# A change to a kernel

A Trainium2 kernel in raw Bass. Each change is traced through the code before it is run; then its result is given, and at the end why.

## The inputs

The reference program's inputs, by name, type and shape:

~~~text
x: float32 [4096, 128]
adj: float32 [4096, 4096]
L0_gnn_kernel: float32 [128, 128]
L0_gnn_bias: float32 [128]
L0_gnn_beta: float32 [4096]
L1_gnn_H_v: float32 [128, 1]
L2_gnn_W: float32 [128, 256]
L2_gnn_b: float32 [128]
L3_gnn_Wq: float32 [128, 128]
L3_gnn_bq: float32 [128]
L3_gnn_Wk: float32 [128, 128]
L3_gnn_bk: float32 [128]
L3_gnn_Wv: float32 [128, 128]
L3_gnn_bv: float32 [128]
L3_gnn_Ws: float32 [128, 128]
L3_gnn_bs: float32 [128]
L3_gnn_Wb: float32 [384, 1]
~~~

## The kernel

This version passes the check below. Parts that the changes do not touch are left out, as marked.

~~~python
from contextlib import ExitStack
import numpy as np
import concourse.bass as bass
from concourse import mybir
F32 = mybir.dt.float32
BF16 = mybir.dt.bfloat16
F16 = mybir.dt.float16
I32 = mybir.dt.int32
ALU = mybir.AluOpType
ACT = mybir.ActivationFunctionType
AX = mybir.AxisListType
P = 128
N = 4096
T = N // P
NB = 8
BW = N // NB
TB = BW // P
NQ = 4
MQ = T // NQ
SEEN = 2 * NQ
H = 4
C = P // H
NC = N // P
QC = 4
QW = QC * P
HALF = QC // 2
NP = N // QW
QUADS = T * NP
NBUF = 6
NBUF2 = 4
STEPS = -(-QUADS // NBUF)
BEHIND = 2 * (NBUF - 1)
FLAT = QUADS + 2 * NBUF
ZERO_ROW = NB * P * T * TB
DB = 3
DT = DB * TB
FIXED = (T - DT) // NBUF2 - 1
# ... lines 38 to 48 left out
def build(nc, x, adj_rows, k0, b0, beta, hv, w2, b2, wq, bq, wkvs, bkvs, wb, out, h1_table, h2_table, kv_table,
          adj_table, mask_table):
    ctx = ExitStack()
    with ctx:
        def sb(name, shape, dt=F32):
            return ctx.enter_context(nc.sbuf_tensor(name, shape, dt))
        def sem(name):
            return ctx.enter_context(nc.semaphore(name))
# ... lines 57 to 65 left out
        zeros = sb("zeros", [P, P])
# ... lines 67 to 77 left out
        h_t = sb("h_t", [P, TB, P + 1])
# ... lines 79 to 100 left out
        stage = sb("stage", [P, NBUF, QC], I32)
        adj_stage = sb("adj_stage", [P, 2, QC], I32)
        node_flat = sb("node_flat", [P, FLAT * QC], I32)
        posi = sb("posi", [P, TB, T], I32)
        sloti = sb("sloti", [P, TB, T], I32)
# ... lines 106 to 112 left out
        ends = sb("ends", [P, T + 1])
        bounds = sb("bounds", [P, T + 1], I32)
# ... lines 115 to 117 left out
        stepsi = sb("stepsi", [P, 2], I32)
# ... lines 119 to 124 left out
        quad_tile = sb("quad_tile", [P, 3 * P], I32)
        quad_first = sb("quad_first", [P, 3 * P])
        cap = sb("cap", [P, 3 * P])
# ... lines 128 to 133 stand in the diff
        half_sum = work[:, 16384:18432].rearrange("p (m n) -> p m n", m=MQ // 2)
        quarter_sum = work[:, 18432:19456].rearrange("p (m n) -> p m n", m=MQ // 4)
        hbeta = work[:, 19456:19968].rearrange("p (t f) -> p t f", t=TB)
        upd = work[:, 22528:23040].rearrange("p (t f) -> p t f", t=TB)
        inv = work[:, 23040:23044]
        ag = work[:, 29568:30592].rearrange("p (h c n) -> p h c n", h=4, c=HALF)
# ... lines 140 to 142 left out
        ac = work[:, 0:3072].rearrange("p (b c n) -> p b c n", b=NBUF, c=QC)
        hg1 = work[:, 3072:6168].rearrange("p (b c f) -> p b c f", b=NBUF, c=QC)
        hg2 = work[:, 2048:4096].rearrange("p (b c f) -> p b c f", b=NBUF2, c=QC)
        kvg = work[:, 0:6144].rearrange("p (b c f) -> p b c f", b=NBUF, c=QC)
        neg = work[:, 6168:6680]
        lgT = work[:, 6680:7704].rearrange("p (b c n) -> p b c n", b=2, c=QC)
        e = work[:, 8704:12800].rearrange("p (b h m) -> p b h m", b=2, h=H)
        e1 = e[:, :, 0, :]
        eT = work[:, 12800:14848].rearrange("p (c h n) -> p c h n", c=QC, h=H)
        kT = work[:, 14848:15360]
        ring2 = work[:, 4112:4112 + 4 * 4096].rearrange("p (q m n) -> p q m n", q=NQ, m=MQ)
# ... lines 154 to 174 left out
        slot_seen = sem("slot_seen")
# ... lines 176 to 181 left out
        list_read = sem("list_read")
        link_i = sem("link_i")
        link_t = sem("link_t")
        link_l = sem("link_l")
# ... lines 186 to 192 stand in the diff
        first_staged = sem("first_staged")
        staged2 = sem("staged2")
        ag_full = [sem(f"ag_full{h}") for h in range(4)]
        ag_stored = [sem(f"ag_stored{h}") for h in range(4)]
# ... lines 197 to 199 left out
        row_stored = [sem(f"row_stored{b}") for b in range(TB)]
# ... lines 201 to 247 left out
        post_done = {k: sem(f"post_done{k}") for k in (1, 2, 3)}
# ... lines 249 to 251 left out
        slot_full = [sem(f"slot_full{q}") for q in range(NQ)]
        slot_used = [sem(f"slot_used{q}") for q in range(NQ)]
        slot_summed = [sem(f"slot_summed{q}") for q in range(NQ)]
        agg_done = sem("agg_done")
# ... lines 256 to 259 left out
        primed = [flag_ready, flag_ready, slot_seen, agg_out, up_used, up_done, deg_done, place_read,
                  list_read, list_read, list_done, list_done, kT_done, kT_out, s_done, s_read,
# ... lines 262 to 273 left out
        def wait(eng, s, value):
            if isinstance(value, int) and value <= 0:
                return
            eng.wait_ge(s, value)
        def settle(eng):
            eng.nop(nofuse=True)
        def each_tile(eng, body, n=T):
            for b in range(TB):
                body(b, b)
            with eng.Fori(1, n // TB) as i:
                for b in range(TB):
                    body(TB * i + b, b)
        def overlapped(eng, head, tail, lead=1, n=T):
            for t in range(lead):
                head(t, t)
            for b in range(TB):
                head(b + lead, (b + lead) % TB)
                tail(b, b)
            with eng.Fori(1, n // TB - 1) as i:
                for b in range(TB):
                    head(TB * i + b + lead, (b + lead) % TB)
                    tail(TB * i + b, b)
            for b in range(TB):
                if b + lead < TB:
                    head(n - TB + b + lead, b + lead)
                tail(n - TB + b, b)
        def rows_stored(eng, k, t, b):
            wait(eng, row_stored[b], 4 * T * (k - 1) + 4 * (t - b))
        def wide_row(v):
            return v.rearrange("p (a f) -> p a f", a=1).to_broadcast([P, FT, P])
# ... lines 304 to 309 left out
        def turns_of(eng):
            return eng.value_load(stepsi[0:1, 0:1], min_val=1, max_val=STEPS)
        def each_quad(eng, body, last=None):
            last = turns_of(eng) if last is None else last
            with eng.Fori(0, last) as i:
                for b in range(NBUF):
                    body(Quad(i, b))
            return last
        def sparse_quads(eng, body, beside=None, between=None):
# ... lines 319 to 325 left out
            last = eng.value_load(stepsi[0:1, 1:2], min_val=FIXED + 1, max_val=MOST2)
            with eng.Fori(FIXED, last) as i:
                for b in range(NBUF2):
                    body(Quad(i, b, NBUF2))
            return last
        def first_sparse(eng):
            return eng.value_load(bounds[0:1, DT:DT + 1], min_val=DT, max_val=DT * NP)
# ... lines 333 to 337 left out
        def adj_loaded(eng, k, g, turns=None):
            parts = {1: 2, 2: 1, 3: 3}[k]
            copied = 16 if k != 2 and g.b < NBUF - 1 else 0
            done = 32 * loads_of_layer_1(g, turns) - copied if k == 3 else 0
            eng.wait_ge(ac_full[k][g.b], 16 * parts * (g.turn + 1) - copied + done)
        def nodes_gathered(eng, k, g, turns=None):
            done = 16 * QC * loads_of_layer_1(g, turns) if k == 3 else 0
            eng.wait_ge(hg_full[k][g.b], 16 * QC * (g.turn + 1) + done)
        def quad_value(eng, table, q, most):
            return eng.value_load(table[0:1, bass.ds(q, 1)], min_val=0, max_val=most)
        class Link:
            def __init__(self, dve, s, per, turn=0):
                self.dve, self.s, self.per, self.base, self.n = dve, s, per, per * turn, 0
            def __call__(self, ins):
                self.n += 1
                assert self.n <= self.per
                ins.then_inc(self.s, 1)
                self.dve.wait_ge(self.s, self.base + self.n)
                settle(self.dve)
            def end(self):
                assert self.n == self.per, self.n
        def adj_block(nb, q):
            return adj_rows[bass.ds(nb * (P * T * TB), P * T * TB), :].rearrange(
                "(p m t) n -> p m (t n)", p=P, m=T)[:, q * MQ:(q + 1) * MQ, :]
        @block.sync
        def _(sp):
            block_rows = adj_block
# ... lines 365 to 367 left out
            for q in range(2):
                sp.dma_start(ring[:, q, :, :], block_rows(0, q)).then_inc(slot_full[q], 16)
            for dst, src in ((k0_sb[:, :], k0), (w2_sb[:, :, :], w2.rearrange("(a f) o -> f a o", a=2)),
                             (hv_bc[:, :], hv.rearrange("f a -> a f").to_broadcast([P, P])),
                             (beta_sb[:, :], beta.rearrange("(t p) -> p t", p=P)),
                             (wq_sb[:, :], wq), (bq_sb[:, :], bq.rearrange("(p a) -> p a", a=1)),
                             (b0_bc[:, :], b0.rearrange("(a f) -> a f", a=1).to_broadcast([P, P])),
                             (b2_bc[:, :], b2.rearrange("(a f) -> a f", a=1).to_broadcast([P, P])),
                             (wb_bc[:, :], wb.rearrange("f a -> a f").to_broadcast([P, 3 * P]))):
                with nc.allow_non_contiguous_dma(reason="small constants"):
                    sp.dma_start(dst, src).then_inc(ld, 16)
            for j, (w, b) in enumerate(zip(wkvs, bkvs)):
                sp.dma_start(wkvs_sb[:, j * P:(j + 1) * P], w).then_inc(ld, 16)
                sp.dma_start(bkvs_bc[:, j * P:(j + 1) * P],
# ... lines 382 to 402 stand in the diff
                        sp.wait_ge(ready, TB * i + b + 1)
                        rows = table[0:N, :].rearrange("(p m) f -> p m f", p=P)[:, bass.ds(TB * i + b, 1), :]
                        got = h_sb[:, TB * i + b, :] if k == 2 else row[:, b, :]
                        sp.dma_start(rows.rearrange("p m f -> p (m f)"), got).then_inc(row_stored[b], 16)
            def adj_read(eng, k, q):
                if k == 3:
                    eng.wait_ge(s_read, H * q + 1)
                else:
                    s, n = {1: (lgT_ready, 1), 2: (pv_done[2], 2)}[k]
                    eng.wait_ge(s, q + n)
            def load_adj(k):
                begin = first_sparse(sp) if k == 2 else 0
                bufs = BUFS[k]
                def load_index(g):
                    sp.dma_start(stage[:, g.b, :], node_flat[:, bass.ds(QC * g.q, QC)]).then_inc(ac_full[k][g.b], 16)
                def load(g):
                    q, b = g.q + begin, g.b
                    if k == 3:
                        t = quad_value(sp, quad_tile, q, T)
                        sp.dma_start(mk[:, b, :], mask_table[bass.ds(q * P, P), :]).then_inc(ac_full[k][b], 16)
                        sp.dma_start(qs[:, b, :], qT[:, bass.ds(t * P, P)]).then_inc(ac_full[k][b], 16)
                        return
                    sp.dma_start(ac[:, b, :, :], adj_table[bass.ds(q * P + P, P), :]
                                 .rearrange("p (c n) -> p c n", c=QC)).then_inc(ac_full[k][b], 16)
                def store_mask(g):
                    sp.wait_ge(mk_ready, g.q + 3)
                    settle(sp)
                    sp.dma_start(mask_table[bass.ds(g.q * P, P), :], mk[:, g.b, :]).then_inc(mk_stored[g.b], 16)
                def mask_stored(g):
                    sp.wait_ge(mk_stored[g.b], 16 * (g.turn + 1))
                    settle(sp)
                    sp.sem_inc(mk_free, 1)
# ... lines 435 to 445 left out
                if k == 1:
                    end = Quad(steps, 0)
                    sp.wait_ge(mk_ready, end.q + 3)
                    for n in range(NBUF - 1):
                        sp.dma_start(mask_table[bass.ds((end.q + n) * P, P), :], mk[:, 0, :]).then_inc(mk_all, 16)
                    sp.wait_ge(mk_all, 16 * (NBUF - 1))
                    settle(sp)
                for b in range(bufs - 1):
# ... lines 454 to 469 stand in the diff
                nodes_gathered(sp, 1, Quad(turns1, b))
            for q in range(NQ):
                sp.dma_start(ring2[:, q, :, :], block_rows(0, q)).then_inc(slot_full[q], 16)
            store_rows(2)
            load_adj(2)
            store_rows(3)
            sp.wait_ge(post_done[3], T + 1)
# ... lines 477 to 484 left out
        def _(pool):
            for s in primed:
                pool.sem_inc(s, 1)
            nc.gpsimd.iota(iota_s[:, :, :], [[1, P], [0, T]], 0, 0, True).then_inc(iotas, 1)
            nc.gpsimd.iota(iota_r[:, :], [[1, T]], -N // 2, T, True).then_inc(iotas, 1)
            nc.gpsimd.iota(iota_n[:, :], [[P, NC]], 0, 1, True).then_inc(iotas, 1)
            nc.gpsimd.iota(iota_j[:, :, :], [[0, TB], [QW, NP]], 0, 0, True).then_inc(iotas, 1)
            nc.gpsimd.iota(row0[:, :], [[P * T * TB, NB], [1, TB]], -ZERO_ROW, 0, True).then_inc(iotas, 1)
# ... lines 493 to 504 left out
            nc.gpsimd.memset(zeros[:, :], 0.0).then_inc(cst, 1)
            nc.gpsimd.memset(half_neg[:, :], 0.5 * NEG).then_inc(cst, 1)
            pool.wait_ge(cst, 4)
            nc.gpsimd.affine_select(out=ident[:, :], in_=ident[:, :], compare_op=ALU.not_equal, fill=1.0,
                                    base=0, pattern=[[-1, P]], channel_multiplier=1).then_inc(cst, 1)
            nc.gpsimd.memset(node_flat[:, :], N).then_inc(padded, 1)
# ... lines 511 to 526 stand in the diff
                pool.wait_ge(adj_staged, 2 * i + h // 2 + 1)
                pool.wait_ge(ag_stored[h], 16 * i + 16)
                settle(pool)
                for c in range(HALF):
                    at = h % 2 * HALF + c
# ... lines 532 to 550 stand in the diff
                first = pool.value_load(pairs[0:1, bass.ds(n, 1)], min_val=0, max_val=QUADS // 2)
                end = pool.value_load(pairs[0:1, bass.ds(n + 1, 1)], min_val=1, max_val=QUADS // 2)
# ... lines 553 to 567 stand in the diff
                bufs = BUFS[k]
                firsts = {1: NBUF - 1, 2: NBUF2, 3: NBUF - 1}
                def place_index(g):
                    nc.gpsimd.tensor_copy(stage[:, g.b, :], node_flat[:, bass.ds(QC * (g.q + begin), QC)]).then_inc(first_staged, 1)
                def gather(g):
# ... lines 573 to 575 left out
                    elif k == 2:
# ... lines 577 to 579 left out
                    settle(pool)
                    for c in range(QC):
                        nc.gpsimd.indirect_dma_start(
                            out=rows[:, b, c, :], out_offset=None, in_=table,
                            in_offset=bass.IndirectOffsetOnAxis(ap=stage[:, b, c:c + 1], axis=0)).then_inc(hg_full[k][b], 16)
# ... lines 585 to 591 left out
                for b in range(TB):
                    pool.wait_ge(row_stored[b], 4 * T * k)
                for b in range(bufs - 1):
                    gather(Quad(0, b, bufs))
                steps = sparse_quads(pool, step) if k == 2 else each_quad(pool, step, turns)
                for b in range(bufs - 1):
                    nodes_gathered(pool, k, Quad(steps, b, bufs), turns)
                    settle(pool)
# ... lines 600 to 606 stand in the diff
            nc.gpsimd.memset(acc3, 0.0).then_inc(state_reset[3], 1)
            gather_nodes(3)
        @block.scalar
        def _(act):
            def normalise(k):
# ... lines 612 to 614 left out
                def relu(t, b):
# ... lines 616 to 620 left out
                    to = h_sb[:, t, :] if k == 0 else h_t[:, b, 0:P]
                    nc.scalar.activation(to, x_sb[:, t, :], ACT.Relu, bias=nmean[:, bass.ds(t, 1)],
                                         scale=rstd[:, bass.ds(t, 1)]).then_inc(ht_ready[k], 1)
# ... lines 624 to 626 left out
                    nc.scalar.activation(hT[:, b % 2, :], ps[:, b % 2, 0:P], ACT.Copy).then_inc(hT_ready, 1)
                    if k == 3 and not (isinstance(t, int) and t == 0):
                        queries(t - 1, (b - 1) % TB)
                def queries(t, b):
# ... lines 631 to 638 stand in the diff
                    queries(T - 1, (T - 1) % TB)
            def dense_out(nb):
                act.wait_ge(agg_done, NB + nb + 1)
                act.wait_ge(dense_turned, nb)
                nc.scalar.activation(aggT2, ps[:, 4 + nb, :], ACT.Copy).then_inc(agg_out, 1)
            def use_exp():
                nc.scalar.activation(tiny[:, 0:1], ones[:, 0:1], ACT.Exp)
# ... lines 646 to 654 stand in the diff
                ins.then_inc(hbeta_ready, 1)
                act.wait_ge(flag_ready, nb + 1)
                for q in range(NQ):
                    act.wait_ge(slot_full[q], 16 * nb + 16)
                    for half in range(2):
                        act.wait_ge(slot_seen, SEEN * nb + 2 * q + half + 1)
                        settle(act)
                        for m in range(MQ // 2 * half, MQ // 2 * (half + 1)):
                            for t in range(TB):
                                ins = nc.scalar.activation(unread[:, m % (MQ // 2) * TB + t, :],
# ... lines 665 to 674 stand in the diff
                act.wait_ge(mx_ready[1], q + 2)
                act.wait_ge(eT_done[1], q + 1)
                act.wait_ge(pv_read[1], q + 1)
# ... lines 678 to 684 left out
            def turned1(g):
                act.wait_ge(eT_done[1], g.q + 2)
                act.wait_ge(pv_done[1], g.q + 2)
                nc.scalar.activation(eT[:, :, 0, :], ps[:, 3, :].rearrange("p (c n) -> p c n", c=QC),
# ... lines 689 to 699 left out
            for s in range(NQ, DB * NQ):
                nb, q = s // NQ, s % NQ
                act.wait_ge(slot_used[q] if q < NQ - 1 else agg_done, NB + nb)
                settle(act)
                act.dma_start(ring2[:, q, :, :], adj_block(nb, q)).then_inc(slot_full[q], 16)
                if q == NQ - 1:
# ... lines 706 to 726 left out
            def turned3(g, c):
                act.wait_ge(eT_done[3], QC * g.q + c + 2)
# ... lines 729 to 767 left out
        def _(dve):
# ... lines 769 to 772 left out
            def moments(k, count):
                if count is not None:
                    dve.wait_ge(stat_done[k], count)
                link = Link(dve, link_ln, 8, k)
# ... lines 777 to 789 left out
                link.end()
                nc.vector.tensor_copy(lnw[:, 0, :], nmean[:, :]).then_inc(ln_ready, 1)
            def node_terms(k):
                def score(t, b):
                    dve.wait_ge(ht_ready[1], t + 1)
                    wait(dve, post_done[1], t)
                    nc.vector.tensor_tensor_reduce(out=junk, in0=h_t[:, b, 0:P], in1=hv_bc[:, :], scale=1.0,
                                                   scalar=0.0, op0=ALU.mult, op1=ALU.add,
                                                   accum_out=h_t[:, b, P:P + 1]).then_inc(post_done[1], 1)
                def products(t, b):
# ... lines 800 to 810 left out
                    ins.then_inc(post_done[k], 1)
# ... lines 812 to 814 left out
            def mark(nb):
                dve.wait_ge(slot_seen, SEEN * nb + SEEN + 1)
                nc.vector.tensor_scalar(flag[:, :, :], seen_of(nb)[:, :, :], 0.0, None, ALU.not_equal).then_inc(flag_ready, 1)
            def place(nb):
# ... lines 819 to 843 left out
                link(nc.vector.tensor_scalar(pairs[:, bass.ds(2 * nb + 1, 2)], bounds[:, bass.ds(nb * TB + 2, TB // 2, step=2)], 1,
                                             None, ALU.logical_shift_right))
                link.end()
            def code(nb, j):
# ... lines 848 to 850 left out
                nc.vector.tensor_tensor(coded[:, b, 1, :, :], iota_c, chunk[:, j:j + 1, :]
                                        .to_broadcast([P, NC, T]), ALU.is_equal).then_inc(link_t, 1)
                nc.vector.tensor_tensor(onehot[:, b, :, :], iota_s[:, :, :], slot[:, j:j + 1, :]
                                        .to_broadcast([P, P, T]), ALU.is_equal)
                dve.wait_ge(link_t, n + 1)
                nc.vector.tensor_tensor(coded[:, b, 0, :, :], coded[:, b, 1, :, :], iota_r[:, :]
                                        .rearrange("p (a m) -> p a m", a=1).to_broadcast([P, NC, T]), ALU.mult).then_inc(coded_ready, 1)
# ... lines 858 to 860 left out
            def lists(nb, j):
                n = nb * TB + j
                link = Link(dve, link_l, 1, n)
                begin = dve.value_load(bounds[0:1, bass.ds(n, 1)], min_val=0, max_val=QUADS - NP)
                place = bass.ds(QC * begin, NC)
                dve.wait_ge(list_read, n + 2)
                dve.wait_ge(fold_done, n + 1)
                settle(dve)
                got, there = ps[:, 7 if j % 2 else 3, P:P + NC], present[:, j, :]
                nc.vector.scalar_tensor_tensor(idxf[:, 0, :], got, -0.5 * N, there, ALU.add, ALU.mult)
                link(nc.vector.scalar_tensor_tensor(idxf[:, 1, :], got, row0[:, bass.ds(n, 1)], there, ALU.add, ALU.mult))
                nc.vector.tensor_scalar(node_flat[:, place], idxf[:, 0, :], float(N), None, ALU.add)
                nc.vector.tensor_scalar(adj_flat[:, place], idxf[:, 1, :], float(TB), float(ZERO_ROW), ALU.mult,
                                        ALU.add).then_inc(list_read, 1)
                link.end()
            def number_quads():
                link = Link(dve, link_q, 12)
                ends_in = ends[:, 1:T + 1].rearrange("p (a t) -> p a t", a=1).to_broadcast([P, 3, T])
                nums = qnum[:, :].rearrange("p (c a) -> p c a", a=1).to_broadcast([P, 3, T])
# ... lines 880 to 885 left out
                first = begin
                link(nc.vector.tensor_tensor(first, qnum[:, :], begin, ALU.is_equal))
                for n, (v, table) in enumerate(((tile, quad_tile), (first, quad_first))):
# ... lines 889 to 894 left out
                    link(nc.vector.tensor_copy(table[:, :], ps[:, 1, 0:3 * P]))
                link(nc.vector.tensor_scalar(cap[:, :], quad_first[:, :], LOW - HIGH, HIGH, ALU.mult, ALU.add))
                link(nc.vector.tensor_tensor(sparse[:, :], ends[:, T:T + 1], ends[:, DT:DT + 1], ALU.subtract))
                nc.vector.tensor_scalar(below[:, :], step_at2[:, :], sparse[:, 0:1], None, ALU.is_lt)
                link(nc.vector.tensor_scalar(step_at[:, :], step_at[:, :], ends[:, T:T + 1], None, ALU.is_lt))
                nc.vector.tensor_reduce(steps[:, 0:1], step_at[:, :], AX.X, ALU.add)
                link(nc.vector.tensor_reduce(steps[:, 1:2], below[:, :], AX.X, ALU.add))
                link.end()
                nc.vector.tensor_copy(stepsi[:, :], steps[:, :]).then_inc(tables_ready, 1)
                dve.wait_ge(tables_ready, 1)
            def reduce_slot(nb, q):
                dve.wait_ge(slot_full[q], 16 * nb + 16 if not isinstance(nb, int) else 16 * (nb + 1))
                link = Link(dve, link_sum, 2, nb * NQ + q)
                link(nc.vector.tensor_tensor(half_sum, ring[:, q, 0:MQ // 2, :], ring[:, q, MQ // 2:MQ, :], ALU.add))
                link(nc.vector.tensor_tensor(quarter_sum, half_sum[:, 0:MQ // 4, :], half_sum[:, MQ // 4:MQ // 2, :], ALU.add))
                link.end()
                if q == 0:
                    dve.wait_ge(deg_done, nb + 1)
                nc.vector.tensor_tensor(degp[:, q, :], quarter_sum[:, 0, :], quarter_sum[:, 1, :],
                                        ALU.add).then_inc(slot_summed[q], 1)
            def update(nb):
                link = Link(dve, link_up, 3, nb)
                xs = x_sb[:, bass.ds(nb * TB, TB), :]
                got = ps[:, 1, :].rearrange("p (t f) -> p t f", t=TB)
                dve.wait_ge(deg_done, nb + 2)
                link(nc.vector.tensor_tensor(inv, ps[:, 6, 0:TB], beta_sb[:, bass.ds(nb * TB, TB)], ALU.add))
# ... lines 921 to 927 left out
                link(nc.vector.tensor_tensor(xs, upd, b0_bc[:, :].rearrange("p (a f) -> p a f", a=1)
                                             .to_broadcast([P, TB, P]), ALU.add))
                link.end()
                row_stats(1, nb)
            def block0(nb, last):
                for q in range(NQ):
                    reduce_slot(nb, q)
                    if last is not None:
                        if q == 0:
                            place(last)
                        else:
                            list_quarters(last, q - 1)
                        code(last, q)
                        if q == 0:
                            update(last)
                        if q > 1:
                            lists(last, q - 2)
                dve.wait_ge(agg_done, nb + 1)
                nc.vector.tensor_copy(aggT[:, :], ps[:, 0, :]).then_inc(agg_out, 1)
                mark(nb)
                if last is not None:
                    list_quarters(last, TB - 1)
                    lists(last, TB - 2)
                    lists(last, TB - 1)
            for i in range(2):
                dve.wait_ge(x_full[i], 16)
                for n in range(NB // 2):
                    row_stats(0, NB // 2 * i + n)
            moments(0, NB)
# ... lines 957 to 959 left out
            dve.wait_ge(padded, 3)
            link = Link(dve, link_s, 2)
# ... lines 962 to 964 left out
            link(nc.vector.tensor_scalar(row0[:, :], row0[:, :], 0.5 * N * TB, 1.0 / TB, ALU.add, ALU.mult))
            link.end()
            nc.vector.memset(ends[:, 0:1], 0.0)
            nc.vector.memset(pairs[:, 0:1], 0.0)
            nc.vector.memset(bounds[:, 0:1], 0.0).then_inc(bounds_ready, 1)
            dve.wait_ge(bounds_ready, 1)
            block0(0, None)
# ... lines 972 to 977 stand in the diff
            list_quarters(NB - 1, 0)
            code(NB - 1, 2)
            list_quarters(NB - 1, 1)
            lists(NB - 1, 0)
            code(NB - 1, 3)
            list_quarters(NB - 1, 2)
            lists(NB - 1, 1)
            list_quarters(NB - 1, 3)
            lists(NB - 1, 2)
            lists(NB - 1, 3)
            moments(1, NB)
# ... lines 989 to 992 left out
            def logits(g):
# ... lines 994 to 998 left out
                link = Link(dve, link_a, 1, q)
                link(nc.vector.tensor_scalar(neg, ac[:, b, :, :].rearrange("p c n -> p (c n)"), 0.0, NEG,
                                             ALU.is_equal, ALU.mult))
                link.end()
                for c in range(QC):
# ... lines 1004 to 1006 left out
            def maxima(g):
                q, b = g.q, g.b
                old = best[:, (b - 1) % NBUF:(b - 1) % NBUF + 1]
                capped = cap[:, bass.ds(q, 1)]
                dve.wait_ge(lg_done, q + 2)
                link = Link(dve, link_m, 2, q)
                link(nc.vector.tensor_reduce(want, ps[:, b % 2, :], AX.X, ALU.max))
                link(nc.vector.scalar_tensor_tensor(best[:, b:b + 1], old, capped, want, ALU.min, ALU.max))
                link.end()
                nc.vector.scalar_tensor_tensor(grown[:, b:b + 1], old, capped, best[:, b:b + 1], ALU.min, ALU.subtract)
                nc.vector.tensor_scalar(nbest[:, b:b + 1], best[:, b:b + 1], -1.0, None, ALU.mult).then_inc(mx_ready[1], 1)
            def add_up(g):
                q, b = g.q, g.b
                t = quad_value(dve, quad_tile, q, T)
                total = totals[:, bass.ds(t, 1), :].rearrange("p t a -> p (t a)")
                dve.wait_ge(al_ready[1], q + 2)
                dve.wait_ge(e_ready[1], q + 3)
                settle(dve)
                nc.vector.scalar_tensor_tensor(total, total, alpha[:, b:b + 1], part[:, b:b + 1], ALU.mult, ALU.add)
                dve.wait_ge(pv_done[1], q + 3)
                settle(dve)
# ... lines 1028 to 1030 left out
                settle(dve)
            def finish1():
                link = Link(dve, link_e[1], 1 + GROUPS)
# ... lines 1034 to 1044 left out
                link.end()
# ... lines 1046 to 1050 left out
            nc.vector.tensor_scalar(hmean, ps[:, 6, 0:P], 1.0 / N, None, ALU.mult).then_inc(post_done[1], 1)
            dve.wait_ge(post_done[1], T + 1)
            nc.vector.memset(sm[:, 3:3 + NBUF], 0.0)
            nc.vector.memset(totals[:, :, :], 1.0)
            nc.vector.tensor_copy(acc, hmean.rearrange("p (a f) -> p a f", a=1)
                                  .to_broadcast([P, T + 1, P])).then_inc(state_reset[1], 1)
# ... lines 1057 to 1060 left out
            end = Quad(each_quad(dve, step1), 0)
            dve.wait_ge(e_ready[1], end.q + 3)
            settle(dve)
# ... lines 1064 to 1067 left out
            def step2(g):
# ... lines 1069 to 1072 left out
                settle(dve)
                nc.vector.tensor_copy(stage[:, b, :], node_flat[:, bass.ds(QC * (ahead.q + begin2), QC)]).then_inc(staged2, 1)
                dve.wait_ge(pv_done[2], q + 3)
                settle(dve)
                nc.vector.tensor_tensor(acc[:, t, :], acc[:, t, :], ps[:, b, 0:P], ALU.add).then_inc(pv_read[2], 1)
                dve.wait_ge(pv_read[2], q + 3)
                settle(dve)
            link = Link(dve, link_w, 1)
            nc.vector.tensor_tensor(wb_bc[:, 0:P], wb_bc[:, 0:P], wb_bc[:, 2 * P:3 * P], ALU.add)
            link(nc.vector.tensor_tensor(wb_bc[:, P:2 * P], wb_bc[:, P:2 * P], wb_bc[:, 2 * P:3 * P], ALU.subtract))
            link.end()
            for n, rows in enumerate((wkvs_sb, bkvs_bc)):
                ins = nc.vector.tensor_tensor_reduce(out=junks[:, n, :], in0=rows[:, 2 * P:3 * P], in1=wb_bc[:, P:2 * P], scale=1.0,
                                                     scalar=0.0, op0=ALU.mult, op1=ALU.add,
                                                     accum_out=rows[:, 3 * P:3 * P + 1])
# ... lines 1088 to 1091 left out
            def add_block(nb):
                rows = acc[:, TB * nb:TB * nb + TB, :]
                dve.wait_ge(dense_turned, nb + 1)
                settle(dve)
                nc.vector.tensor_tensor(rows, rows, ps[:, 7, :].rearrange("p (t f) -> p t f", t=TB),
# ... lines 1097 to 1118 left out
            def scores(g):
                q, b = g.q, g.b
                if not isinstance(q, int):
                    dve.wait_ge(eT_done[3], QC * q - QC + 1)
# ... lines 1123 to 1138 left out
            def turned3(g, c):
                dve.wait_ge(eT_done[3], QC * g.q + c + 2)
# ... lines 1141 to 1214 left out
            nc.vector.memset(qT[:, T * P:(T + 1) * P], 0.0).then_inc(post_done[3], 1)
            dve.wait_ge(post_done[3], T)
# ... lines 1217 to 1224 left out
            end = Quad(each_quad(dve, step3, turns3), 0)
            dve.wait_ge(e_ready[3], H * end.q + H + 3)
# ... lines 1227 to 1229 left out
        def _(pe):
# ... lines 1231 to 1233 left out
            def project(k):
# ... lines 1235 to 1238 left out
                def turn(t, b):
                    pe.wait_ge(ht_ready[k], t + 1)
                    wait(pe, hT_ready, T * (k - 2) + t - 1)
                    nc.tensor.transpose(ps[:, b % 2, 0:P], h_t[:, b, 0:P], ident[:, :]).then_inc(tr_done, 1)
                def multiply(t, b):
                    pe.wait_ge(hT_ready, T * (k - 2) + t + 1)
                    wait(pe, post_done[k], t - 1)
                    rows, bank = hT[:, b % 2, :], 2 + b % 2
# ... lines 1247 to 1264 left out
            def a_list(nb, j):
                n = nb * TB + j
                pe.wait_ge(coded_ready, n + 1)
                pe.wait_ge(list_read, n + 1)
# ... lines 1269 to 1276 left out
            def block0(nb, last):
# ... lines 1278 to 1280 left out
                for q in range(NQ):
                    pe.wait_ge(slot_full[q], 16 * (nb + 1))
# ... lines 1283 to 1287 left out
                    if q < NQ - 1:
                        ins.then_inc(slot_used[q], 1)
                    else:
# ... lines 1291 to 1293 left out
                        ins.then_inc(agg_done, 1)
# ... lines 1295 to 1299 left out
                for q in range(NQ):
                    pe.wait_ge(slot_summed[q], nb + 1)
# ... lines 1302 to 1327 left out
            mm(ps[:, 6, 0:P], zeros[:, :], ident[:, :], start=False, stop=True).then_inc(mean_done, 1)
# ... lines 1329 to 1359 left out
            pe.wait_ge(post_done[2], T)
# ... lines 1361 to 1368 left out
            def dense(u):
                nb, m = u // T, u % T
                q = m // MQ
                if m % MQ == 0:
                    pe.wait_ge(slot_full[q], 16 * (NB + nb + 1))
                ins = mm(ps[:, 4 + nb, :], h_sb[:, m, :], ring2[:, q, m % MQ, :], start=(m == 0), stop=(m == T - 1))
                if m == T - 1:
                    ins.then_inc(agg_done, 1)
                elif m % MQ == MQ - 1:
                    ins.then_inc(slot_used[q], 1)
            def turn_block(nb):
                pe.wait_ge(agg_out, NB + nb + 2)
# ... lines 1381 to 1394 left out
            pe.wait_ge(post_done[3], T)
# ... lines 1396 to 1402 left out
            def scores(g):
# ... lines 1404 to 1407 left out
                for h in range(H):
                    rows = slice(C * h, C * h + C)
                    mm(ps[:, 1 + h, :], qs[rows, b, :], kT[rows, :], start=True, stop=True).then_inc(s_done, 1)
# ... lines 1411 to 1446 left out
def kernel(**inputs):
# ... lines 1448 to 1464 left out
    h1_table, h2_table, kv_table, adj_table = (
# ... lines 1466 to 1473 left out
~~~

## The check

Each version is built for the chip and then run in the instruction-level simulator with its race detector on. The run must end, and the outputs must be finite and agree with the reference within bounds. A version can fail by a data race, a semaphore race, a deadlock, NaN or inf, wrong values, a read of memory that it has not written, or a refusal by the build. The simulator fills memory that was never written with NaN and refuses most reads of bytes that still belong to an earlier tile. The race detector takes semaphore waits and drains, with what follows from them, as order. Queue order serves between TensorE's matmuls and transposes, except in the row-tile case below; on another engine it does not order a compute instruction's write after an earlier compute instruction's read, whatever the distance. It also counts as data races, when nothing orders them, two engines on one PSUM bank and 32-partition quadrant, reads included; two matmuls from different row tiles of one tiling mode into one bank and quadrant; and two Pool instructions in which different Q7 cores both read or both write the same 16 partitions, the cores being counted from each operand's start partition. A wait on an engine's compute instruction covers its earlier compute instructions. Most reads of SBUF or PSUM bytes last written under another tensor's name are refused, padding included.

## Change 1, to the kernel above

~~~diff
--- before.py
+++ after.py
@@ -128,6 +128,7 @@
         idxf = sb("idxf", [P, 2, NC])
         adj_flat = sb("adj_flat", [P, FLAT * QC], I32)
         pairs = sb("pairs", [P, 2 * NB + 1], I32)
+        last_pair = sb("last_pair", [P, 1], I32)
         ring = work[:, 0:4 * 4096].rearrange("p (q m n) -> p q m n", q=NQ, m=MQ)
         selfterm = work[:, 16384:20480].rearrange("p (t f) -> p t f", t=T)
         degp = work[:, 20480:22528].rearrange("p (q n) -> p q n", q=NQ)
@@ -186,7 +187,7 @@
         link_q = sem("link_q")
         link_s = sem("link_s")
         pads = sem("pads")
-        ag_all = sem("ag_all")
+        adj_pads = sem("adj_pads")
         padded = sem("padded")
         bounds_ready = sem("bounds_ready")
         adj_staged = sem("adj_staged")
@@ -382,21 +383,21 @@
                              b.rearrange("(a f) -> a f", a=1).to_broadcast([P, P])).then_inc(ld, 16)
             for q in range(2, NQ):
                 sp.dma_start(ring[:, q, :, :], block_rows(0, q)).then_inc(slot_full[q], 16)
-            with sp.Fori(1, NB) as nb:
-                for q in range(NQ):
-                    sp.wait_ge(slot_used[q] if q < NQ - 1 else agg_done, nb)
-                    sp.wait_ge(slot_summed[q], nb)
-                    settle(sp)
-                    sp.wait_ge(slot_seen, SEEN * nb - SEEN + 2 * q + 3)
-                    sp.dma_start(ring[:, q, :, :], block_rows(nb, q)).then_inc(slot_full[q], 16)
+            def store_half(i, h):
+                sp.dma_start(adj_table[bass.ds((2 * i + h // 2) * P + P, P), h % 2 * HALF * P:(h % 2 + 1) * HALF * P]
+                             .rearrange("p (c n) -> p c n", c=HALF), ag[:, h, :, :]).then_inc(ag_stored[h], 16)
+            sp.wait_ge(padded, 3)
+            for h in range(4):
+                spare = (QUADS + BEHIND + 3 + h // 2) * P
+                sp.dma_start(adj_table[spare:spare + P, h % 2 * HALF * P:(h % 2 + 1) * HALF * P]
+                             .rearrange("p (c n) -> p c n", c=HALF), ag[:, h, :, :]).then_inc(ag_stored[h], 16)
             sp.wait_ge(cst, 5)
             for table, width in ((h1_table, P + 1), (h2_table, P), (kv_table, 2 * P)):
                 for lo in range(0, width, P):
                     hi = min(width, lo + P)
                     sp.dma_start(table[N:N + 1, lo:hi], zeros[0:1, 0:hi - lo]).then_inc(pads, 16)
             def store_rows(k):
-                table, row, ready = {1: (h1_table, h_t[:, :, :], post_done[1]),
-                                     2: (h2_table, None, post_done[2]),
+                table, row, ready = {2: (h2_table, None, post_done[2]),
                                      3: (kv_table, kvrow, post_done[3])}[k]
                 with sp.Fori(0, T // TB) as i:
                     for b in range(TB):
@@ -454,16 +455,23 @@
                     adj_loaded(sp, k, Quad(steps, b, bufs), steps)
                     settle(sp)
                 return steps
-            sp.wait_ge(list_read, T + 2)
-            settle(sp)
+            with sp.Fori(0, 2 * NB) as n:
+                sp.wait_ge(list_read, 2 * n + 4)
+                settle(sp)
+                first = sp.value_load(pairs[0:1, bass.ds(n, 1)], min_val=0, max_val=QUADS // 2)
+                end = sp.value_load(pairs[0:1, bass.ds(n + 1, 1)], min_val=1, max_val=QUADS // 2)
+                with sp.Fori(first, end) as i:
+                    for h in range(4):
+                        sp.wait_ge(ag_full[h], 32 * i + 32)
+                        settle(sp)
+                        store_half(i, h)
             last = sp.value_load(pairs[0:1, 2 * NB:2 * NB + 1], min_val=1, max_val=QUADS // 2)
-            for n in range(BEHIND):
-                sp.dma_start(adj_table[bass.ds(last * (2 * P) + (n + 3) * P, P), :].rearrange("p (c n) -> p c n", c=QC),
-                             zeros[:, :].rearrange("p (a n) -> p a n", a=1).to_broadcast([P, QC, P])).then_inc(pads, 16)
-            store_rows(1)
             sp.wait_ge(tables_ready, 1)
-            sp.wait_ge(pads, 16 * (5 + BEHIND))
-            sp.wait_ge(ag_all, 1)
+            sp.wait_ge(pads, 16 * 5)
+            sp.wait_ge(adj_pads, 16 * BEHIND)
+            for h in range(4):
+                sp.wait_ge(ag_stored[h], 16 * last + 16)
+                settle(sp)
             turns1 = load_adj(1)
             sp.wait_ge(link_e[1], 1)
             for b in range(NBUF - 1):
@@ -511,16 +519,6 @@
             nc.gpsimd.memset(adj_flat[:, :], ZERO_ROW).then_inc(padded, 1)
             nc.gpsimd.memset(ag[:, :, :, :], 0.0).then_inc(padded, 1)
             pool.wait_ge(padded, 3)
-            def store_half(i, h):
-                pool.dma_start(adj_table[bass.ds((2 * i + h // 2) * P + P, P), h % 2 * HALF * P:(h % 2 + 1) * HALF * P]
-                               .rearrange("p (c n) -> p c n", c=HALF), ag[:, h, :, :]).then_inc(ag_stored[h], 16)
-            for h in range(3):
-                spare = (QUADS + BEHIND + 3 + h // 2) * P
-                pool.dma_start(adj_table[spare:spare + P, h % 2 * HALF * P:(h % 2 + 1) * HALF * P]
-                               .rearrange("p (c n) -> p c n", c=HALF), ag[:, h, :, :]).then_inc(ag_stored[h], 16)
-            for n in range(2):
-                pool.dma_start(adj_table[(QUADS + BEHIND + 2) * P:(QUADS + BEHIND + 3) * P, n * HALF * P:(n + 1) * HALF * P]
-                               .rearrange("p (c n) -> p c n", c=HALF), ag[:, 3, :, :]).then_inc(ag_full[3], 16)
             def place_quad(i, n):
                 nc.gpsimd.tensor_copy(adj_stage[:, n, :], adj_flat[:, bass.ds(2 * QC * i + QC * n, QC)]).then_inc(adj_staged, 1)
             def gather_half(i, h):
@@ -532,19 +530,11 @@
                     nc.gpsimd.indirect_dma_start(
                         out=ag[:, h, c, :], out_offset=None, in_=adj_rows,
                         in_offset=bass.IndirectOffsetOnAxis(ap=adj_stage[:, h // 2, at:at + 1], axis=0)).then_inc(ag_full[h], 16)
-            def half_gathered(i, h):
-                pool.wait_ge(ag_full[h], 32 * i + 32)
-                settle(pool)
             def gather_pair(i):
-                place_quad(i, 0)
-                gather_half(i, 0)
-                half_gathered(i, 3)
-                store_half(i - 1, 3)
-                place_quad(i, 1)
-                for h in range(1, 4):
-                    gather_half(i, h)
-                    half_gathered(i, h - 1)
-                    store_half(i, h - 1)
+                for n in range(2):
+                    place_quad(i, n)
+                    for h in (2 * n, 2 * n + 1):
+                        gather_half(i, h)
             with pool.Fori(0, 2 * NB) as n:
                 pool.wait_ge(list_read, 2 * n + 4)
                 settle(pool)
@@ -553,15 +543,9 @@
                 with pool.Fori(first, end) as i:
                     gather_pair(i)
             last = pool.value_load(pairs[0:1, 2 * NB:2 * NB + 1], min_val=1, max_val=QUADS // 2)
-            gather_pair(last)
-            half_gathered(last + 1, 3)
-            store_half(last, 3)
-            for h in range(3):
-                pool.wait_ge(ag_stored[h], 16 * last + 32)
+            for h in range(4):
+                pool.wait_ge(ag_full[h], 32 * last)
                 settle(pool)
-            pool.wait_ge(ag_stored[3], 16 * last + 32)
-            settle(pool)
-            pool.sem_inc(ag_all, 1)
             def gather_nodes(k):
                 rows, table = {1: (hg1, h1_table), 2: (hg2, h2_table), 3: (kvg, kv_table)}[k]
                 begin = first_sparse(pool) if k == 2 else 0
@@ -600,7 +584,7 @@
                 if k == 2:
                     pool.wait_ge(staged2, bufs * steps)
                     settle(pool)
-            pool.wait_ge(pads, 16 * (5 + BEHIND))
+            pool.wait_ge(pads, 16 * 5)
             gather_nodes(1)
             gather_nodes(2)
             pool.wait_ge(link_e[2], T // FT)
@@ -631,8 +615,14 @@
                     act.wait_ge(proj_done, T * (k - 2) + t + 1)
                     nc.scalar.activation(qT[:, bass.ds(t * P, P)], ps[:, 4 + b % 2, 0:P], ACT.Identity,
                                          bias=bq_sb[:, 0:1]).then_inc(q_out, 1)
-                if k in (0, 1):
+                def store_row(t, b):
+                    act.wait_ge(post_done[1], t + 1)
+                    rows = h1_table[0:N, :].rearrange("(p m) f -> p m f", p=P)[:, bass.ds(t, 1), :]
+                    act.dma_start(rows.rearrange("p m f -> p (m f)"), h_t[:, b, :]).then_inc(row_stored[b], 16)
+                if k == 0:
                     each_tile(act, relu)
+                elif k == 1:
+                    overlapped(act, relu, store_row, 2)
                 else:
                     overlapped(act, relu, features, 2)
                 if k == 3:
@@ -646,9 +636,17 @@
             normalise(0)
             act.wait_ge(ld, 16 * NLD)
             act.wait_ge(ht_ready[0], T)
-            def see(nb, b):
+            def load_quarter(nb, q):
+                act.wait_ge(slot_used[q] if q < NQ - 1 else agg_done, nb)
+                act.wait_ge(slot_summed[q], nb)
+                act.wait_ge(slot_seen, SEEN * nb - SEEN + 2 * q + 3)
+                settle(act)
+                act.dma_start(ring[:, q, :, :], adj_block(nb, q)).then_inc(slot_full[q], 16)
+            def see(nb, b, first=False, final=False):
                 act.wait_ge(agg_out, nb + 1)
                 settle(act)
+                if not first:
+                    load_quarter(nb, NQ - 1)
                 for t in range(TB):
                     ins = nc.scalar.activation(hbeta[:, t, :], h_sb[:, nb * TB + t, :], ACT.Copy,
                                                scale=beta_sb[:, bass.ds(nb * TB + t, 1)])
@@ -665,10 +663,20 @@
                                                            ring[:, q, m, t * P:(t + 1) * P], ACT.Abs,
                                                            accum_out=seen[:, b, t, q * MQ + m:q * MQ + m + 1])
                         ins.then_inc(slot_seen, 1)
-            with act.Fori(0, NB // 2) as i:
-                see(2 * i, 0)
+                    if q and not final:
+                        load_quarter(nb + 1, q - 1)
+            see(0, 0, first=True)
+            with act.Fori(0, NB // 2 - 1) as i:
                 see(2 * i + 1, 1)
+                see(2 * i + 2, 0)
+            see(NB - 1, 1, final=True)
             normalise(1)
+            act.wait_ge(list_read, T + 2)
+            settle(act)
+            last = act.value_load(pairs[0:1, 2 * NB:2 * NB + 1], min_val=1, max_val=QUADS // 2)
+            for n in range(BEHIND):
+                act.dma_start(adj_table[bass.ds(last * (2 * P) + (n + 1) * P, P), :].rearrange("p (c n) -> p c n", c=QC),
+                              zeros[:, :].rearrange("p (a n) -> p a n", a=1).to_broadcast([P, QC, P])).then_inc(adj_pads, 16)
             grown, nbest, alpha, part = (sm[:, 3 + NBUF * n:3 + NBUF * n + NBUF] for n in range(1, 5))
             def exps1(g):
                 q, b = g.q, g.b
@@ -972,6 +980,10 @@
             with dve.Fori(1, NB) as nb:
                 block0(nb, nb - 1)
             place(NB - 1)
+            link = Link(dve, link_s, 2, 1)
+            link(nc.vector.tensor_scalar(last_pair[:, :], ends[:, T:T + 1], 1.0, None, ALU.add))
+            link(nc.vector.tensor_scalar(pairs[:, 2 * NB:2 * NB + 1], last_pair[:, :], 1, None, ALU.logical_shift_right))
+            link.end()
             code(NB - 1, 0)
             update(NB - 1)
             code(NB - 1, 1)
~~~

### Trace

1. The diff, in order.
 - New I32 tile `last_pair`; semaphore `ag_all` replaced by `adj_pads`.
 - SP no longer reloads `ring`. It primes `ag_stored[0..3]` with spare rows of `adj_table`, and its `store_rows` loses k = 1.
 - SP takes over the stores of `ag` in a nested loop. The ten pad stores leave SP, and its final waits change.
 - Pool loses its stores, its priming and every `half_gathered`. `gather_pair` becomes place, two gathers, place, two gathers. The extra `gather_pair(last)` goes.
 - ACT gains `store_row`, `load_quarter` and the ten pads with `adj_pads`.
 - DVE rewrites `pairs[:, 16]` through `last_pair`.

2. Pair count. DVE writes `ends[T] + 1` to `last_pair`, then shifts right by 1 into `pairs[:, 16]`. For 255 quads this gives 128, for 256 also 128, within QUADS // 2 = 128. `link_s` had two increments; `Link(..., 2, 1)` has base 2 and waits for 3 and 4. The readers of `pairs[16]` wait for `list_read` 34 (2 primed plus 32 lists), and the last lists follow the rewrite. Closed.

3. Pads. Pair i fills rows 2i+1 and 2i+2 (in units of P). The last pair, index last−1, ends at 2·last, and pads fill 2·last+1 to 2·last+10. With E quads, loads reach at most five quads of rounding plus five of lookahead, row E+10. Covered. The top pad row is 266; the spares are 269 and 270, and row 270 was written before too. `zeros` is written before the `padded` increments; DVE waits for `padded` 3 and then drives `list_read`, on which ACT waits. Closed.

4. Ring reloads on ACT. In see(0), after q = 1, `load_quarter(1, 0)` waits for `slot_used[0]` 1, `slot_summed[0]` 1 and `slot_seen` 3 (1 primed plus two halves). In see(1), quarter 3 needs `agg_done` 1 and `slot_seen` 8−8+6+3 = 9, both available once `agg_out` has reached 2 and see(0) is complete. In see(6), quarters 0 to 2 of block 7 are loaded; see(7) loads quarter 3 only. PE's `agg_done`, which releases quarter 3, needs `hbeta_ready`, incremented in the `see` of that block, before the next `see` waits for that `agg_done`. DVE's sum of the quarter precedes its work for the last block. No cycle appears in the printed lines.

5. `store_row`. `overlapped(act, relu, store_row, 2)` issues relu 0 and 1, then relu 2 with store 0, and so on. Reusing `h_t` slot 0 for t = 4 comes in the trip of store 2, after store 0 was issued, so a `rows_stored` wait of 4·4 = 16 can be met. The relu's own wait is among the left-out lines. The store waits for `post_done[1]` t+1, and DVE's score itself waited for `ht_ready`. Closed as far as printed.

6. Semaphores of `ag`. Each `ag_stored[h]` starts with 16 from the spare store. Pool's gather 0 waits for 16; gather i waits for 16i+16, which is store i−1. Each half gives 2·16 = 32 to `ag_full[h]`; SP waits for 32i+32. No second gather of a half can begin before its store ends, so increments do not mix. SP's end wait of 16·last+16 covers all stores, and `adj_pads` 160 covers the pads. Does SP block Pool? Pool waits only for SP's stores, and both follow the same `pairs` bounds.

7. `adj_stage`, two slots of four indices. `place_quad(i, n)` writes `adj_stage[:, n, :]`. `gather_half(i, h)` issues two indirect DMAs with the offset operand `adj_stage[:, h // 2, at:at + 1]`. Before the change, `half_gathered(i, h - 1)` waited for halves 0 to 2 of pair i, and `half_gathered(i, 3)` stood before `place_quad(i, 1)`. So each slot was rewritten only after the completion of the gathers that had read it.

8. The new order for i = 0 and 1, with `ag_stored` all at 16:
 - place(0,0); wait `adj_staged` 1; gathers of halves 0 and 1.
 - place(0,1); wait `adj_staged` 2; gathers of halves 2 and 3.
 - place(1,0) rewrites slot 0.

 Which wait stands between the gathers of halves 0 and 1 of pair 0 and place(1,0)? Pool's waits there are `ag_stored[2]` and `ag_stored[3]` at 16, both satisfied by spare stores, and `adj_staged` 2. None needs `ag_full[0]` or `ag_full[1]`. The wait for `ag_stored[0]` 32 comes after place(1,0). If the pair loop ends in between, `list_read` comes from DVE and says nothing of these gathers.

9. Does `adj_staged` 2 cover it? That wait completes place(0,1) and, by the check's rule, Pool's earlier compute instructions. If the offset read belonged only to the Pool instruction, this would order it. The gather is a DMA, however, with its own completion semaphore; the Trainium skill's page on DMA says that only the full increment tells that a DMA has finished. It also has Q7 cores produce the descriptors, but does not say that a later Pool semaphore marks that an indirect DMA's offsets have been read. The offset tile therefore stays an operand of an unfinished DMA.

10. A middle trip. Before place(i,0), the latest store Pool knows of is (i−2, 3) from `ag_stored[3]` 16i; the gathers (i−1, 0) and (i−1, 1) may be in flight. Before place(i,1), Pool knows of stores (i−1, 0) and (i−1, 1), through `ag_stored` 16i+16. SP issues halves in order 0 to 3, so these do not imply gathers (i−1, 2) and (i−1, 3). Both slots are exposed in every pair after the first. The last trip has the same gap; the new waits for `ag_full` 32·last come after all rewrites.

11. Weighing. Counts, pads, ring loads and row stores close. What remains is the write of `adj_stage` by `tensor_copy` against the offset read of the previous pair's indirect DMAs, their completion waits having moved to SP without a path back to Pool in time. It occurs at the second pair on every schedule if the detector holds the offset read until the DMA completes. The remaining doubt is whether `adj_staged` serves as order. A data race is forecast.

Verdict before the run: it fails with a data race (chance of passing: 40 in 100).

### Result

The version failed with a data race.

~~~text
RaceCondition: Single-core race (core 0)
WRITE(adj_stage) without proper synchronization with prior op READ(adj_stage) that updates ag_full0 to 16, but this WRITE only waited on ag_full0 >= 0.
Prior Instruction I-1480 :  PL DMACopy out=[dt.float32@work_set+29568:[[30592, 128], [1, 128]]] in=[dt.float32@in_adj_rows_set:[[128, 131200], [1, 128]], dt.int32@adj_stage_set:[[8, 128], [1, 1]], R[Pool_last_index_1478]] queue=qPoolDynamic mode=Copy oob_is_err=True cce_op=AluOpType.bypass single_packet=False ant_dge_precooked=False  update:S[ag_full0]+=16
Current Instruction I-1460 :  PL TensorCopy out=[dt.int32@adj_stage_set:[[8, 128], [1, 4]]] in=[dt.int32@adj_flat_set:R[Pool_tmp_1465][[1072, 128], [1, 4]]]  update:S[adj_staged]++1
~~~

## Trying a fix

Steps 8 and 10 found it: I-1460 is `place_quad`'s `tensor_copy`, I-1480 a `gather_half` read of `adj_stage` that takes `ag_full0` to 16. Before rewriting slot n, Pool must see `ag_full[2 * n]` and `ag_full[2 * n + 1]` at `32 * i`. Waiting inside `place_quad` covers both slots.

~~~diff
--- before.py
+++ after.py
@@ -521,4 +521,7 @@
             pool.wait_ge(padded, 3)
             def place_quad(i, n):
+                for h in (2 * n, 2 * n + 1):
+                    pool.wait_ge(ag_full[h], 32 * i)
+                    settle(pool)
                 nc.gpsimd.tensor_copy(adj_stage[:, n, :], adj_flat[:, bass.ds(2 * QC * i + QC * n, QC)]).then_inc(adj_staged, 1)
             def gather_half(i, h):
~~~

Each half adds 32 per pair, so `32 * i` counts exactly the gathers that read the slot before. The next increments of `ag_full` are issued by Pool after the wait, so no count mixes, and the gathers need nothing later from Pool, so no cycle arises. The first pair waits for 0 held in a register, which should pass. The greater risk is a second fault in the moved ring loads, row stores or pads, whose partners are partly left out. Chance of passing: 83 in 100.

The patched version passed the check.

The run confirms that waiting for `ag_full[2 * n]` and `ag_full[2 * n + 1]` at `32 * i` orders both slots, and that the wait for 0 in the first pair passes; the patched version was not run on a chip. It cures the fault. Each rewrite waits only for the gathers that read its own slot, so halves 2 and 3 may stay in flight across the next `place_quad(i, 0)`. The stores stay on SP.

## Why change 1 failed

The deciding rule comes from the message: the offset read stays open until the DMA's own semaphore is known, and `adj_staged` does not close it. The Trainium skill's DMA page states that once the full increment has arrived, the DMA's data has landed. Before the change, Pool's own `half_gathered` waits, placed ahead of its stores, closed those reads before either slot was rewritten.

Chip harm is unclear: Q7 cores build the descriptors, and whether the offsets have been read when a later Pool semaphore fires is not established here.

The trace in hindsight. The forecast was right. Step 8 decided it by running pairs 0 and 1 and finding no wait on `ag_full[0]` before place(1,0); step 7 had named what protected the slots earlier. The result settles the doubt left by steps 9 and 11: `adj_staged` does not order the offset read for this detector. Step 10's second exposed slot, slot 1, has no failing run of its own; the patched version guards both slots. One phrase in step 6 is false: "Pool waits only for SP's stores"; it also waits on `list_read` from DVE and on its own `adj_staged`. Step 4's remark that DVE's sum of a quarter precedes its work for the last block holds in full only for quarter 0: `place(last)`, `code(last, 0)` and `update(last)` come before the sum of quarter 1. Step 5 rests on a relu wait that is left out, and step 4 on a PE wait for `hbeta_ready` that is left out too.

To carry over. When completion waits on indirect gathers move to another engine, check the offset tile as well as the data buffer: each rewrite needs to be ordered after the DMA's completion, and a later compute instruction's increment on the issuing engine does not provide that in this check.
